# A change to a kernel

A Trainium2 kernel in raw Bass. Each change is traced through the code before it is run; then its result is given, and at the end why.

## The inputs

From the reference program:

~~~python
kernel_name = 'mk_xattn_ffn_d1_seqx_r4_c7e211'
~~~

The reference program's inputs, by name, type and shape:

~~~text
x: float32 [4, 512, 1024]
ctx_4096: float32 [4, 64, 1024]
L0_xattn_Wq: float32 [1536, 1024]
L0_xattn_Wk: float32 [384, 1024]
L0_xattn_Wv: float32 [384, 1024]
L0_xattn_Wo: float32 [1024, 1536]
L0_ffn_w_gate: float32 [2752, 1024]
L0_ffn_w_up: float32 [2752, 1024]
L0_ffn_w_down: float32 [1024, 2752]
~~~

## The kernel

This version passes the check below. Parts that the changes do not touch are left out, as marked.

~~~python
from contextlib import ExitStack
import concourse.bass as bass
from concourse import mybir
ALU = mybir.AluOpType
ACT = mybir.ActivationFunctionType
F32 = mybir.dt.float32
F16 = mybir.dt.float16
BF16 = mybir.dt.bfloat16
AX = mybir.AxisListType
P = 128
B = 4
T = 512
C = 64
S = T + C
D = 1024
KD = D // P
HD = 96
KV = 4
G = 4
H = KV * G
TT = T // P
ST = TT + 1
QC = 3
EPS = 1e-5
W_UP = 2.0 ** 6
O_UP = 2.0 ** 4
SCALE = float(HD) ** -0.5
NG = 3
NS = 4
EV = 16
I = 2752
# ... lines 32 to 35 left out
IC = -(-I // P)
I_LAST = I - (IC - 1) * P
QMAX = 127.0
S_MIN = 1e-8
MAGIC = 1.5 * 2.0 ** 23
TILES = B * TT
UNIT_STEPS = list(range(GU)) + [GU + 1, GU + 3]
NUNIT = GU + DN
def unit_shape(n):
# ... lines 45 to 58 stand in the diff
    return [("WO", kv, t, h) for t in range(TT) for h in range(2)]
# ... lines 60 to 81 stand in the diff
STAGE = stage_plan()
NW = len(STAGE)
def attention_phase(nc, x, ctxT, wqT, wkT, wvT, woT, w_gu, w_dn, x2, inv_d, gu_q, dn_q, s_d):
    uses = bank_plan()
    at = {u: i for i, u in enumerate(uses)}
    NU = len(uses)
    with ExitStack() as ctx:
        def sb(name, shape, dt):
            return ctx.enter_context(nc.sbuf_tensor(name, shape, dt))
# ... lines 91 to 94 left out
        ident = sb("ident", [P, P], F32)
        minus_half = sb("minus_half", [P, TT], F32)
        ident_b = sb("ident_b", [P, P], BF16)
        x_acc = sb("x_acc", [P, TT, D], F32)
        xc = sb("xc", [P, 2, D], F32)
        stats = sb("stats", [P, TT, 2, 6], F32)
        mean_var = sb("mean_var", [P, TT, 2], F32)
        var_eps = sb("var_eps", [P, TT], F32)
        rstd = sb("rstd", [P, TT], F32)
        xnT_hi = sb("xnT_hi", [P, KD, S], F16)
# ... lines 105 to 114 stand in the diff
        wv_lo = sb("wv_lo", [P, 3072], F16)
        q_hi = sb("q_hi", [P, 2, G, T], F16)
        q_lo = sb("q_lo", [P, 2, G, T], F16)
        k_hi = sb("k_hi", [P, KV, S], F16)
        k_lo = sb("k_lo", [P, KV, S], F16)
        v_sb = sb("v_sb", [P, ST, KV, HD + 1], F32)
        p_sb = sb("p_sb", [P, 2, ST, T], F32)
# ... lines 122 to 128 stand in the diff
        w_int = sb("w_int", [P, I], BF16)
        w_t = sb("w_t", [P, IC * P], BF16)
        w_amax = sb("w_amax", [P, 1], F32)
        w_inv = sb("w_inv", [P, 1], F32)
        s_now = sb("s_now", [P, NUNIT], F32)
        mx_parts = sb("mx_parts", [P, TT, G, 2], F32)
        mx = sb("mx", [P, TT, G], F32)
        m_row = sb("m_row", [P, T], F16)
        ps_g = [psum(f"ps_g{i}", [P, 512], F32) for i in range(NG)]
        ps_s = [psum(f"ps_s{i}", [P, 512], F32) for i in range(NS)]
        ps_o = psum("ps_o", [P, 512], F32)
        consts = sem("consts")
        dconsts = sem("dconsts")
        x_in = [sem(f"x_in{i}") for i in range(2)]
        acc_in = sem("acc_in")
        ctx_in_s = sem("ctx_in_s")
        w_in_s = sem("w_in_s")
        w_up = sem("w_up")
        w_out = sem("w_out")
# ... lines 148 to 151 left out
        ln_st = sem("ln_st")
        ln_pow = sem("ln_pow")
        ln_y = sem("ln_y")
        g_done = sem("g_done")
        s_done = sem("s_done")
        p_done = sem("p_done")
        pv_done = sem("pv_done")
        raw_done = sem("raw_done")
        ev_hi = sem("ev_hi")
        ev_lo = sem("ev_lo")
        ctx_hi = sem("ctx_hi")
        ctx_lo = sem("ctx_lo")
        v_done = sem("v_done")
        sum_in = sem("sum_in")
        inv_done = sem("inv_done")
        inv_out = sem("inv_out")
        inv_in = sem("inv_in")
        o_mul = sem("o_mul")
        o_hi_s = sem("o_hi_s")
        o_lo_s = sem("o_lo_s")
        mx_red = sem("mx_red")
        mx_done = sem("mx_done")
        m_neg = sem("m_neg")
# ... lines 175 to 177 left out
        reader = {"T": ev_lo, "K": ev_lo, "Q": ev_lo, "V": v_done, "M": mx_red, "MT": m_neg, "W": w_copied,
                  "WO": acc_done}
        split_kinds = ("T", "K", "Q")
        def kind_uses(kind):
            same = split_kinds if kind in split_kinds else (kind,)
            return [u for u in uses if u[0] in same]
        place = {u: kind_uses(u[0]).index(u) for u in uses}
# ... lines 185 to 196 stand in the diff
                sp.wait_ge(w_out, b * NW + (NW0 + n))
                if STAGE[n][0] == "w":
                    u = STAGE[n][1]
                    rows, cols = unit_shape(u)
                    src = (w_gu[bass.ds(b * (2 * QI) + u * P, rows), :] if u < GU
                           else w_dn[bass.ds(b * (DN * P) + (u - GU) * P, P), :])
                    sp.dma_start(w_in[0:rows, 0:cols], src).then_inc(w_in_s, EV)
                else:
                    kind, k = STAGE[n]
                    sp.dma_start(w_in[:], (wqT if kind == "q" else woT)[k]).then_inc(w_in_s, EV)
            def store_tile(b, u):
                blocks = -(-unit_shape(u)[1] // P)
                last = ("W", u, unit_banks(u) - 1)
# ... lines 210 to 257 stand in the diff
                    if ("MT", j // G + 1) in extra_uses(j):
                        place_maxima(b, j // G + 1)
                sp.dma_start(s_d[bass.ds(b, 1)].rearrange("o p n -> (o p) n"), s_now[:]).then_inc(s_stored, EV)
                for t in range(TT):
                    sp.wait_ge(acc_done, b * NACC + (place[("WO", KV - 1, t, 1)] + 2))
                    sp.dma_start(x2[bass.ds(b * T + t * P, P), :], x_acc[:, t, :]).then_inc(out_s, EV)
# ... lines 264 to 269 stand in the diff
            nc.gpsimd.memset(ident[:], 1.0).then_inc(consts, 1)
            pool.wait_ge(consts, 2)
            nc.gpsimd.affine_select(out=ident[:], in_=ident[:], pattern=[[-1, P]], compare_op=ALU.is_equal,
# ... lines 273 to 308 stand in the diff
                ws = [slice(c * KV * HD + k * HD, c * KV * HD + (k + 1) * HD) for c in range(KD)]
                three(o, [(wk_hi[:, w], wk_lo[:, w], xnT_hi[:, c, s], xnT_lo[:, c, s])
                          for c, w in enumerate(ws)]).then_inc(g_done, 1)
            def v_proj(b, s):
                rows = P if s < TT else C
                o = claim(b, ("V", s))[0:rows, 0:KV * HD]
                t = slice(s * P, s * P + rows)
                ws = [slice(c * KV * HD, (c + 1) * KV * HD) for c in range(KD)]
# ... lines 317 to 332 stand in the diff
                                          start=True, stop=True)
                else:
                    for i in range(TT):
                        mm = nc.tensor.matmul(o[:, i * C:(i + 1) * C], q_hi[0:HD, kv % 2, g, i * P:(i + 1) * P],
                                              k_hi[0:HD, kv, T:S], start=True, stop=True)
                mm.then_inc(g_done, 1)
            def max_rows(b, kv):
                o = claim(b, ("MT", kv))
                pe.wait_ge(mx_done, b * KV + (kv + 1))
# ... lines 342 to 370 stand in the diff
                if g == 0:
                    pe.wait_ge(w_out, b * NW + (NW0 + 1 + STAGE.index(("w", u))))
                for c in range(8 * g, min(8 * g + 8, -(-cols // P))):
                    w = min(P, cols - c * P)
                    at_c = (c - 8 * g) * P
                    mm = nc.tensor.transpose(o[0:w, at_c:at_c + rows], w_int[0:rows, c * P:c * P + w],
                                             ident_b[0:rows, 0:rows])
                mm.then_inc(g_done, 1)
            def out_proj(b, kv, t, h):
                if t == 0 and h == 0:
                    pe.wait_ge(o_lo_s, b * H + (kv + 1) * G)
                    pe.wait_ge(w_out, b * NW + (NW0 + 1 + STAGE.index(("o", kv))))
# ... lines 383 to 416 stand in the diff
        q_pieces = {q: [(q, slice(0, HD), slice(0, HD)), (G - 1, slice(HD, P), slice(32 * q, 32 * q + 32))]
                    for q in range(QC)}
        def head_rows(t_sb, kv, g):
            return t_sb[0:HD, kv % 2, g, :] if g < QC else t_sb[HD:P, kv % 2, :, :]
        def tmp_rows(g):
            return o_tmp[0:HD, 0, :] if g < QC else o_tmp[HD:P, :, :]
        @block.scalar
        def _(act):
            DOWN = 1.0 / W_UP
            def w_split(hi, b, n):
                act.wait_ge(w_in_s, b * (NW * EV) + n * EV)
                nc.scalar.activation(hi, w_in[:], ACT.Copy, scale=W_UP).then_inc(w_up, 1)
            def query_hi(b, kv, q):
# ... lines 430 to 447 stand in the diff
                w = w_in[0:rows, 0:cols]
                nc.scalar.activation(w, w, ACT.Copy, bias=MAGIC, scale=w_inv[0:rows, :]).then_inc(w_up, 1)
            def weights_out(b, u, g):
                rows, cols = unit_shape(u)
                filled(act, b, ("W", u, g))
                if g == 0:
# ... lines 454 to 460 stand in the diff
                if full < blocks:
# ... lines 462 to 470 stand in the diff
                    nc.scalar.activation(p_sb[0:rows, j % 2, t, :], ps_s[i % NS][0:rows, :], ACT.Exp,
# ... lines 472 to 534 stand in the diff
            def w_split(hi, lo, b, n):
# ... lines 536 to 546 stand in the diff
                dve.nop(nofuse=True)
# ... lines 548 to 576 stand in the diff
                    nc.vector.tensor_reduce(mx[:], mx_parts[:], AX.X, ALU.max).then_inc(mx_done, 1)
            def invert(b, j):
                dve.wait_ge(sum_in, b * (H * EV) + (j + 1) * EV)
# ... lines 580 to 591 stand in the diff
                s = s_now[0:rows, u:u + 1]
                first = b * (3 * NUNIT) + 3 * u
                dve.wait_ge(w_in_s, b * (NW * EV) + (NW0 + 1 + STAGE.index(("w", u))) * EV)
                nc.vector.tensor_reduce(w_amax[0:rows, :], w_in[0:rows, 0:cols], AX.X, ALU.max,
                                        apply_absolute_value=True).then_inc(w_small, 1)
                dve.wait_ge(w_small, first + 1)
                if u == 0:
                    dve.wait_ge(s_stored, b * EV + EV)
                nc.vector.tensor_scalar(s, w_amax[0:rows, :], 1.0 / QMAX, S_MIN, ALU.mult, ALU.max).then_inc(w_small, 1)
                dve.wait_ge(w_small, first + 2)
                nc.vector.reciprocal(w_inv[0:rows, :], s).then_inc(w_small, 1)
            def round_off(b, u):
                rows, cols = unit_shape(u)
                dve.wait_ge(w_up, b * NW + (NW0 + 1 + STAGE.index(("w", u))))
                nc.vector.tensor_scalar(w_int[0:rows, 0:cols], w_in[0:rows, 0:cols], MAGIC, None,
                                        ALU.subtract).then_inc(w_out, 1)
            def out_lo(b, j):
                kv, g = j // G, j % G
# ... lines 610 to 678 stand in the diff
    NUSE = QU * B
    TAIL = QI - 512
    with ExitStack() as ctx:
        def sb(name, shape, dt):
            return ctx.enter_context(nc.sbuf_tensor(name, shape, dt))
# ... lines 684 to 688 left out
        ident = sb("ident_h", [P, P], BF16)
        minus_half = sb("minus_half2", [P, 1], F32)
# ... lines 691 to 706 left out
        var_eps = sb("var_eps2", [P, 1], F32)
        rstd = sb("rstd2", [P, 1], F32)
# ... lines 709 to 792 left out
            def power(t):
                pool.wait_ge(x_small, t * NX + 4)
                nc.gpsimd.tensor_tensor(rstd[:], var_eps[:], minus_half[:], ALU.pow).then_inc(x_pow, 1)
# ... lines 796 to 1047 left out
    rows = [[kv * G * HD + (c * HD + i if i < HD else 3 * HD + 32 * c + i - HD) for c in range(QC) for i in range(P)]
            for kv in range(KV)]
# ... lines 1050 to 1069 left out
~~~

## The check

Each version is built for the chip and then run in the instruction-level simulator with its race detector on. The run must end, and the outputs must be finite and agree with the reference within bounds. A version can fail by a data race, a semaphore race, a deadlock, NaN or inf, wrong values, a read of memory that it has not written, or a refusal by the build. The simulator fills memory that was never written with NaN and refuses most reads of bytes that still belong to an earlier tile.

## Change 1, to the kernel above

~~~diff
--- before.py
+++ after.py
@@ -45,14 +45,29 @@
     return (P if n < GU - 1 else GU_LAST, D) if n < GU else (P, I)
 def unit_banks(n):
     return -(-unit_shape(n)[1] // 1024)
+T_STEPS = (9, 10, 11, 12)
+Q0_STEP = 13
+STEPS = H + 3
+PRO = [("T", t, h) for t in range(TT) for h in range(2)] + [("Q", 0, c) for c in range(QC)]
+NPRO = len(PRO)
+def opening():
+    kv_uses = [("K", k, h) for k in range(KV) for h in range(2)] + [("V", s) for s in range(ST)]
+    maxima = [("M", 0, g, t) for g in range(G) for t in range(ST)]
+    uses = kv_uses[:2]
+    for i, u in enumerate(kv_uses[2:]):
+        uses += [u] + maxima[3 * i:3 * i + 3]
+        if u == ("V", 2):
+            uses.append(("MT", 0))
+    return uses
+def max_uses(j):
+    kv, g = j // G, j % G
+    if g in (1, 2) and kv + 1 < KV:
+        return [("M", kv + 1, 2 * (g - 1) + i, t) for i in range(2) for t in range(ST)]
+    return []
 def bank_plan():
-    uses = [("T", t, h) for t in range(TT) for h in range(2)]
-    uses += [("K", k, h) for k in range(KV) for h in range(2)]
-    uses += [("V", s) for s in range(ST)]
-    uses += [("Q", 0, c) for c in range(QC)]
-    uses += [("M", 0, g, t) for g in range(G) for t in range(ST)] + [("MT", 0)]
-    for j in range(H + 2):
-        uses += extra_uses(j)
+    uses = opening()
+    for j in range(STEPS):
+        uses += max_uses(j) + extra_uses(j)
     uses += wo_uses(KV - 1)
     return uses
 def wo_uses(kv):
@@ -60,22 +75,24 @@
 def extra_uses(j):
     kv, g = j // G, j % G
     uses = [("W", n, i) for n, at_step in enumerate(UNIT_STEPS) if at_step == j - 1 for i in range(unit_banks(n))]
-    if kv >= KV:
-        return uses
     if g == 0 and kv + 1 < KV:
         uses += [("Q", kv + 1, c) for c in range(QC)]
-    if g in (1, 2) and kv + 1 < KV:
-        uses += [("M", kv + 1, 2 * (g - 1) + i, t) for i in range(2) for t in range(ST)]
-        if g == 2:
-            uses.append(("MT", kv + 1))
-    if g == 2 and kv >= 1:
+    if g == 3 and kv in (1, 2):
         uses += wo_uses(kv - 1)
+    if j in (H, H + 1):
+        uses += wo_uses(KV - 2)[(j - H) * TT:(j - H + 1) * TT]
+    if j in T_STEPS:
+        uses += [("T", T_STEPS.index(j), h) for h in range(2)]
+    if j == Q0_STEP:
+        uses += [("Q", 0, c) for c in range(QC)]
+    if g == 2 and kv + 1 < KV:
+        uses.append(("MT", kv + 1))
     return uses
-SPLITS = [("q", 1, -1), ("q", 2, 1), ("o", 0, 3), ("q", 3, 5), ("o", 1, 7), ("q", 0, 9), ("o", 2, 11), ("o", 3, 15)]
-NW0 = 3
+SPLITS = [("q", 2, 2), ("o", 0, 3), ("q", 3, 6), ("o", 1, 7), ("q", 0, 10), ("o", 2, 11), ("q", 1, 14), ("o", 3, 15)]
+NW0 = 4
 def stage_plan():
     plan = []
-    for j in range(-1, H):
+    for j in range(H):
         plan += [s[:2] for s in SPLITS if s[2] == j]
         plan += [("w", n) for n, at_step in enumerate(UNIT_STEPS) if at_step == j]
     return plan
@@ -105,10 +122,10 @@
         xnT_lo = sb("xnT_lo", [P, KD, S], F16)
         ctx_in = sb("ctx_in", [P, KD, C], F32)
         w_in = sb("w_in", [P, 3072], F32)
-        wq_hi = sb("wq_hi", [P, 2, 3072], F16)
-        wq_lo = sb("wq_lo", [P, 2, 3072], F16)
-        wo_hi = sb("wo_hi", [P, 3072], F16)
-        wo_lo = sb("wo_lo", [P, 3072], F16)
+        wq_hi = sb("wq_hi", [P, 3072], F16)
+        wq_lo = sb("wq_lo", [P, 3072], F16)
+        wo_hi = sb("wo_hi", [P, 2, 3072], F16)
+        wo_lo = sb("wo_lo", [P, 2, 3072], F16)
         wk_hi = sb("wk_hi", [P, 3072], F16)
         wk_lo = sb("wk_lo", [P, 3072], F16)
         wv_hi = sb("wv_hi", [P, 3072], F16)
@@ -122,7 +139,7 @@
         o_hi = sb("o_hi", [P, 2, QC, T], F16)
         o_lo = sb("o_lo", [P, 2, QC, T], F16)
         o_tmp = sb("o_tmp", [P, QC, T], F32)
-        o_raw = sb("o_raw", [P, T], F32)
+        o_raw = sb("o_raw", [P, 2, T], F32)
         sum_col = sb("sum_col", [P, TT], F32)
         inv_col = sb("inv_col", [P, TT], F32)
         inv_sum = sb("inv_sum", [P, T], F32)
@@ -185,12 +202,16 @@
         count = {kind: len(kind_uses(kind)) for kind in reader}
         NEV, NACC, NM = count["T"], count["WO"], count["M"]
         block = ctx.enter_context(nc.Block())
-        def bank(u):
-            return ps_g[at[u] % NG]
+        def bank(b, u):
+            return ps_g[(PRO.index(u) if b is None else at[u]) % NG]
         def filled(eng, b, u):
-            eng.wait_ge(g_done, b * NU + (at[u] + 2))
+            eng.wait_ge(g_done, PRO.index(u) + 1 if b is None else b * NU + (NPRO + at[u] + 1))
+        def split_no(b, u):
+            return PRO.index(u) + 1 if b is None else b * NEV + (NPRO + place[u] + 1)
+        def tile_no(b, t):
+            return t if b is None else b * TT + (TT + t)
         def split_to(kind, k):
-            return (wq_hi[:, k % 2, :], wq_lo[:, k % 2, :]) if kind == "q" else (wo_hi[:], wo_lo[:])
+            return (wq_hi[:], wq_lo[:]) if kind == "q" else (wo_hi[:, k % 2, :], wo_lo[:, k % 2, :])
         @block.sync
         def _(sp):
             def load_stage(b, n):
@@ -210,48 +231,61 @@
                 sp.wait_ge(w_copied, b * count["W"] + (place[last] + 1))
                 dst = gu_q[bass.ds(b * GU + u, 1)] if u < GU else dn_q[bass.ds(b * DN + (u - GU), 1)]
                 sp.dma_start(dst.rearrange("o p c -> (o p) c"), w_t[:, 0:blocks * P]).then_inc(w_stored, EV)
+            def load_tokens(b, t):
+                if t >= 2:
+                    filled(sp, b, ("T", t - 2, 1))
+                elif b is not None:
+                    sp.wait_ge(g_done, b * NU + NPRO)
+                row = t * P if b is None else ((b + 1) % B) * T + t * P
+                sp.dma_start(xc[:, t % 2, :], x[bass.ds(row, P), :]).then_inc(x_in[t % 2], EV)
             def place_maxima(b, kv):
                 sp.wait_ge(m_neg, b * KV + (kv + 1))
                 sp.dma_start(q_hi[HD:HD + 1, kv % 2, :, :], m_row[0:G, :]).then_inc(m_in, EV)
-            def invert_sums(b, j):
+            def sums_to_columns(b, j):
                 sp.wait_ge(raw_done, b * H + (j + 2))
-                sp.dma_start(sum_col[:], o_raw[HD:HD + 1, :]).then_inc(sum_in, EV)
+                sp.dma_start(sum_col[:], o_raw[HD:HD + 1, j % 2, :]).then_inc(sum_in, EV)
+            def inverses_to_all(b, j):
                 sp.wait_ge(inv_done, b * H + (j + 1))
                 sp.dma_start(inv_d[j], inv_col[:]).then_inc(inv_out, EV)
                 sp.wait_ge(inv_out, b * (H * EV) + (j + 1) * EV)
-                sp.wait_ge(o_mul, b * H + (j + 1))
+                sp.wait_ge(o_mul, b * H + (j + 2))
                 sp.dma_start(inv_sum[0:HD, :], inv_d[j].rearrange("p i -> (p i)").partition_broadcast(HD)).then_inc(
                     inv_in, EV)
             sp.sem_inc(out_s, EV)
             sp.sem_inc(w_stored, EV)
             sp.sem_inc(s_stored, EV)
-            for n, w in enumerate((wkT, wvT, wqT[0])):
-                if n:
-                    sp.wait_ge(w_out, n)
+            load_tokens(None, 0)
+            load_tokens(None, 1)
+            sp.dma_start(w_in[:], wqT[0]).then_inc(w_in_s, EV)
+            sp.dma_start(ctx_in[:], ctxT[0]).then_inc(ctx_in_s, EV)
+            load_tokens(None, 2)
+            load_tokens(None, 3)
+            for n, w in enumerate((wkT, wvT, wqT[1])):
+                sp.wait_ge(w_out, n + 1)
                 sp.dma_start(w_in[:], w).then_inc(w_in_s, EV)
             with sp.Fori(0, B) as b:
-                for t in range(TT):
-                    if t < 2:
-                        sp.wait_ge(g_done, b * NU + 1)
-                    else:
-                        filled(sp, b, ("T", t - 2, 1))
-                    sp.dma_start(xc[:, t % 2, :], x[bass.ds(b * T + t * P, P), :]).then_inc(x_in[t % 2], EV)
-                    if t == 1:
-                        sp.wait_ge(ctx_lo, b + 1)
-                        sp.dma_start(ctx_in[:], ctxT[bass.ds(b, 1)].rearrange("o p k c -> (o p) k c")).then_inc(
-                            ctx_in_s, EV)
-                load_stage(b, 0)
+                place_maxima(b, 0)
                 sp.wait_ge(out_s, b * (EV * TT) + EV)
                 sp.dma_start(x_acc[:], x[bass.ds(b * T, T), :].rearrange("(t p) d -> p t d", p=P)).then_inc(
                     acc_in, EV)
-                place_maxima(b, 0)
-                staged = 1
-                for j in range(H + 1):
+                staged = 0
+                for j in range(STEPS - 1):
+                    if j >= 2:
+                        inverses_to_all(b, j - 2)
                     for _ in [s for s in SPLITS if s[2] == j] + [u for u in UNIT_STEPS if u == j]:
                         load_stage(b, staged)
                         staged += 1
-                    if j:
-                        invert_sums(b, j - 1)
+                    if j == T_STEPS[0] - 2:
+                        load_tokens(b, 0)
+                        load_tokens(b, 1)
+                        sp.wait_ge(ctx_lo, b + 1)
+                        sp.dma_start(ctx_in[:], ctxT[bass.ds((b + 1) % B, 1)].rearrange("o p k c -> (o p) k c")).then_inc(
+                            ctx_in_s, EV)
+                    for t in (2, 3):
+                        if j == T_STEPS[t - 2] + 1:
+                            load_tokens(b, t)
+                    if 1 <= j <= H:
+                        sums_to_columns(b, j - 1)
                     for u, at_step in enumerate(UNIT_STEPS):
                         if at_step == j - 1:
                             store_tile(b, u)
@@ -264,6 +298,9 @@
             sp.wait_ge(s_stored, EV * B + EV)
             sp.wait_ge(w_stored, EV * NUNIT * B + EV)
             sp.wait_ge(out_s, EV * TT * B + EV)
+            for i in range(2):
+                sp.wait_ge(x_in[i], EV * (TT // 2) * (B + 1))
+            sp.wait_ge(ctx_in_s, EV * (B + 1))
         @block.gpsimd
         def _(pool):
             nc.gpsimd.memset(minus_half[:], -0.5).then_inc(consts, 1)
@@ -273,36 +310,42 @@
                                     fill=0.0, base=0, channel_multiplier=1).then_inc(consts, 1)
             pool.wait_ge(consts, 3)
             nc.gpsimd.tensor_copy(ident_b[:], ident[:]).then_inc(consts, 1)
+            def power(b, t):
+                pool.wait_ge(ln_st, tile_no(b, t) * 4 + 4)
+                nc.gpsimd.tensor_tensor(rstd[:, t:t + 1], var_eps[:, t:t + 1], minus_half[:, t:t + 1],
+                                        ALU.pow).then_inc(ln_pow, 1)
+            for t in range(TT):
+                power(None, t)
             with pool.Fori(0, B) as b:
                 for t in range(TT):
-                    pool.wait_ge(ln_st, b * (4 * TT) + (4 * t + 4))
-                    nc.gpsimd.tensor_tensor(rstd[:, t:t + 1], var_eps[:, t:t + 1], minus_half[:, t:t + 1],
-                                            ALU.pow).then_inc(ln_pow, 1)
+                    power(b, t)
         @block.tensor
         def _(pe):
             def claim(b, u):
-                i = at[u] - NG
-                if i >= 0:
-                    v = uses[i]
-                    ahead = 1 if v[0] == "WO" else 0
-                    pe.wait_ge(reader[v[0]], b * count[v[0]] + (place[v] + 1 + ahead))
+                if b is None:
+                    if PRO.index(u) >= NG:
+                        pe.wait_ge(ev_lo, PRO.index(u) - NG + 1)
+                elif at[u] >= NG:
+                    v = uses[at[u] - NG]
+                    before = {"WO": 1, "T": NPRO, "K": NPRO, "Q": NPRO}.get(v[0], 0)
+                    pe.wait_ge(reader[v[0]], b * count[v[0]] + (place[v] + 1 + before))
                 else:
                     pe.wait_ge(acc_done, b * NACC + 1)
-                return bank(u)
+                return bank(b, u)
             def three(o, pairs):
                 for i, (l_hi, l_lo, r_hi, r_lo) in enumerate(pairs):
                     nc.tensor.matmul(o, l_hi, r_hi, start=(i == 0), stop=False)
                     nc.tensor.matmul(o, l_hi, r_lo, start=False, stop=False)
                     mm = nc.tensor.matmul(o, l_lo, r_hi, start=False, stop=(i == len(pairs) - 1))
                 return mm
-            def transposes(b, t):
-                pe.wait_ge(ln_y, b * TT + (t + 1))
-                for h in range(2):
-                    o = claim(b, ("T", t, h))
-                    for i in range(4):
-                        c = (4 * h + i) * P
-                        mm = nc.tensor.transpose(o[:, i * P:(i + 1) * P], xc[:, t % 2, c:c + P], ident[:])
-                    mm.then_inc(g_done, 1)
+            def transposes(b, t, h):
+                if h == 0:
+                    pe.wait_ge(ln_y, tile_no(b, t) + 1)
+                o = claim(b, ("T", t, h))
+                for i in range(4):
+                    c = (4 * h + i) * P
+                    mm = nc.tensor.transpose(o[:, i * P:(i + 1) * P], xc[:, t % 2, c:c + P], ident[:])
+                mm.then_inc(g_done, 1)
             def k_proj(b, k, h):
                 o = claim(b, ("K", k, h))[0:HD, 0:S // 2]
                 s = slice(h * (S // 2), (h + 1) * (S // 2))
@@ -317,16 +360,17 @@
                 three(o, [(xnT_hi[:, c, t], xnT_lo[:, c, t], wv_hi[:, w], wv_lo[:, w])
                           for c, w in enumerate(ws)]).then_inc(g_done, 1)
             def q_proj(b, kv, q):
-                if q == 0:
-                    n = NW0 + 1 + STAGE.index(("q", kv)) if kv else NW0
-                    pe.wait_ge(w_out, b * NW + n)
+                if b is None:
+                    pe.wait_ge(w_out, 1)
+                elif q == 0:
+                    pe.wait_ge(w_out, b * NW + (NW0 if kv == 1 else NW0 + 1 + STAGE.index(("q", kv))))
                 o = claim(b, ("Q", kv, q))
                 ws = [slice(c * QC * P + q * P, c * QC * P + (q + 1) * P) for c in range(KD)]
-                three(o[:], [(wq_hi[:, kv % 2, w], wq_lo[:, kv % 2, w], xnT_hi[:, c, 0:T], xnT_lo[:, c, 0:T])
+                three(o[:], [(wq_hi[:, w], wq_lo[:, w], xnT_hi[:, c, 0:T], xnT_lo[:, c, 0:T])
                              for c, w in enumerate(ws)]).then_inc(g_done, 1)
             def max_scores(b, kv, g, t):
                 if g == 0 and t == 0:
-                    pe.wait_ge(ev_lo, b * NEV + (place[("Q", kv, QC - 1)] + 1))
+                    pe.wait_ge(ev_lo, split_no(b, ("Q", kv, QC - 1) if kv else ("K", 0, 1)))
                 o = claim(b, ("M", kv, g, t))
                 if t < TT:
                     mm = nc.tensor.matmul(o[:], q_hi[0:HD, kv % 2, g, t * P:(t + 1) * P], k_hi[0:HD, kv, 0:T],
@@ -342,29 +386,29 @@
                 for t in range(TT):
                     mm = nc.tensor.transpose(o[0:G, t * P:(t + 1) * P], mx[:, t, :], ident[:])
                 mm.then_inc(g_done, 1)
-            def scores(b, j):
+            def score_tile(b, j, t):
                 kv, g = j // G, j % G
-                if g == 0:
+                if g == 0 and t == 0:
                     pe.wait_ge(m_in, b * (EV * KV) + (kv + 1) * EV)
-                for t in range(ST):
-                    i = j * ST + t
-                    rows = P if t < TT else C
-                    pe.wait_ge(p_done, b * (H * ST) + (i + 1))
-                    o = ps_s[i % NS][0:rows, :]
-                    ks = slice(t * P, t * P + rows)
-                    nc.tensor.matmul(o, k_hi[0:HD + 1, kv, ks], q_hi[0:HD + 1, kv % 2, g, :], start=True, stop=False)
-                    nc.tensor.matmul(o, k_hi[0:HD, kv, ks], q_lo[0:HD, kv % 2, g, :], start=False, stop=False)
-                    nc.tensor.matmul(o, k_lo[0:HD, kv, ks], q_hi[0:HD, kv % 2, g, :], start=False,
-                                     stop=True).then_inc(s_done, 1)
-            def p_times_v(b, j):
+                i = j * ST + t
+                rows = P if t < TT else C
+                pe.wait_ge(p_done, b * (H * ST) + (i + 1))
+                o = ps_s[i % NS][0:rows, :]
+                ks = slice(t * P, t * P + rows)
+                nc.tensor.matmul(o, k_hi[0:HD + 1, kv, ks], q_hi[0:HD + 1, kv % 2, g, :], start=True, stop=False)
+                nc.tensor.matmul(o, k_hi[0:HD, kv, ks], q_lo[0:HD, kv % 2, g, :], start=False, stop=False)
+                nc.tensor.matmul(o, k_lo[0:HD, kv, ks], q_hi[0:HD, kv % 2, g, :], start=False,
+                                 stop=True).then_inc(s_done, 1)
+            def pv_tile(b, j, t):
                 kv = j // G
-                pe.wait_ge(raw_done, b * H + (j + 1))
-                for t in range(ST):
-                    rows = P if t < TT else C
-                    pe.wait_ge(p_done, b * (H * ST) + (NS + j * ST + t + 1))
-                    mm = nc.tensor.matmul(ps_o[0:HD + 1, :], v_sb[0:rows, t, kv, :], p_sb[0:rows, j % 2, t, :],
-                                          start=(t == 0), stop=(t == ST - 1))
-                mm.then_inc(pv_done, 1)
+                rows = P if t < TT else C
+                if t == 0:
+                    pe.wait_ge(raw_done, b * H + (j + 1))
+                pe.wait_ge(p_done, b * (H * ST) + (NS + j * ST + t + 1))
+                mm = nc.tensor.matmul(ps_o[0:HD + 1, :], v_sb[0:rows, t, kv, :], p_sb[0:rows, j % 2, t, :],
+                                      start=(t == 0), stop=(t == ST - 1))
+                if t == ST - 1:
+                    mm.then_inc(pv_done, 1)
             def weight_transposes(b, u, g):
                 rows, cols = unit_shape(u)
                 o = claim(b, ("W", u, g)).bitcast(BF16)
@@ -383,34 +427,35 @@
                 o = claim(b, ("WO", kv, t, h))
                 ts = slice(t * P, (t + 1) * P)
                 ws = [slice(c * D + h * 512, c * D + h * 512 + 512) for c in range(QC)]
-                three(o[:], [(o_hi[:, kv % 2, c, ts], o_lo[:, kv % 2, c, ts], wo_hi[:, w], wo_lo[:, w])
+                three(o[:], [(o_hi[:, kv % 2, c, ts], o_lo[:, kv % 2, c, ts], wo_hi[:, kv % 2, w], wo_lo[:, kv % 2, w])
                              for c, w in enumerate(ws)]).then_inc(g_done, 1)
-            step = {"Q": q_proj, "M": max_scores, "MT": max_rows, "WO": out_proj, "W": weight_transposes}
-            pe.sem_inc(g_done, 1)
+            step = {"T": transposes, "K": k_proj, "V": v_proj, "Q": q_proj, "M": max_scores, "MT": max_rows, "WO": out_proj, "W": weight_transposes}
             pe.sem_inc(pv_done, 2)
             pe.wait_ge(consts, 4)
             pe.wait_ge(dconsts, 2)
+            for u in PRO:
+                if u == ("Q", 0, 0):
+                    pe.wait_ge(ev_lo, 2 * TT)
+                step[u[0]](None, *u[1:])
+            pe.wait_ge(ev_lo, NPRO)
+            pe.wait_ge(w_out, NW0 - 1)
             with pe.Fori(0, B) as b:
-                for t in range(TT):
-                    transposes(b, t)
-                pe.wait_ge(ev_lo, b * NEV + 2 * TT)
-                pe.wait_ge(ctx_lo, b + 2)
-                pe.wait_ge(w_out, b * NW + NW0)
-                for k in range(KV):
-                    for h in range(2):
-                        k_proj(b, k, h)
-                for s in range(ST):
-                    v_proj(b, s)
-                for u in uses:
-                    if u[:2] in (("Q", 0), ("M", 0), ("MT", 0)):
-                        step[u[0]](b, *u[1:])
+                pe.wait_ge(ev_lo, b * NEV + NPRO)
+                pe.wait_ge(ctx_lo, b + 1)
+                for u in opening():
+                    step[u[0]](b, *u[1:])
                 pe.wait_ge(v_done, b * ST + ST)
-                for j in range(H + 2):
-                    if j < H:
-                        scores(b, j)
-                    if 1 <= j <= H:
-                        p_times_v(b, j - 1)
+                for j in range(STEPS):
+                    tiles = [(score_tile, j, t) for t in range(ST)] if j < H else []
+                    tiles += [(pv_tile, j - 1, t) for t in range(ST)] if 1 <= j <= H else []
+                    maxima = max_uses(j)
+                    for i, (tile, head, t) in enumerate(tiles):
+                        tile(b, head, t)
+                        for u in maxima[i:i + 1]:
+                            max_scores(b, *u[1:])
                     for u in extra_uses(j):
+                        if u == ("Q", 0, 0):
+                            pe.wait_ge(ev_lo, split_no(b, ("T", TT - 1, 1)))
                         step[u[0]](b, *u[1:])
                 for u in wo_uses(KV - 1):
                     out_proj(b, *u[1:])
@@ -430,18 +475,18 @@
                 u = ("Q", kv, q)
                 filled(act, b, u)
                 for head, rows, dst in q_pieces[q]:
-                    ins = nc.scalar.activation(q_hi[dst, kv % 2, head, :], bank(u)[rows, :], ACT.Copy, scale=DOWN)
+                    ins = nc.scalar.activation(q_hi[dst, kv % 2, head, :], bank(b, u)[rows, :], ACT.Copy, scale=DOWN)
                 ins.then_inc(ev_hi, 1)
             def neg_max(b, kv):
                 u = ("MT", kv)
                 filled(act, b, u)
                 if kv:
                     act.wait_ge(m_in, b * (EV * KV) + kv * EV)
-                nc.scalar.activation(m_row[0:G, :], bank(u)[0:G, :], ACT.Copy, scale=-1.0).then_inc(m_neg, 1)
+                nc.scalar.activation(m_row[0:G, :], bank(b, u)[0:G, :], ACT.Copy, scale=-1.0).then_inc(m_neg, 1)
             def copy_raw(b, j):
                 act.wait_ge(pv_done, b * H + (j + 3))
                 act.wait_ge(o_mul, b * H + (j + 1))
-                nc.scalar.activation(o_raw[0:HD + 1, :], ps_o[0:HD + 1, :], ACT.Copy).then_inc(raw_done, 1)
+                nc.scalar.activation(o_raw[0:HD + 1, j % 2, :], ps_o[0:HD + 1, :], ACT.Copy).then_inc(raw_done, 1)
             def lift(b, u):
                 rows, cols = unit_shape(u)
                 act.wait_ge(w_small, b * (3 * NUNIT) + 3 * (u + 1))
@@ -454,7 +499,7 @@
                     act.wait_ge(w_stored, b * (NUNIT * EV) + (u + 1) * EV)
                 blocks = min(8, -(-cols // P) - 8 * g)
                 full = min(8, cols // P - 8 * g)
-                o = bank(("W", u, g)).bitcast(BF16)
+                o = bank(b, ("W", u, g)).bitcast(BF16)
                 dst = w_t[:, 8 * g * P:(8 * g + full) * P].rearrange("p (m r) -> p m r", m=full)
                 src = o[:, 0:full * P].rearrange("p (m r) -> p m r", m=full)
                 ins = nc.scalar.activation(dst[:, :, 0:rows], src[:, :, 0:rows], ACT.Copy)
@@ -462,9 +507,10 @@
                     ins = nc.scalar.activation(w_t[0:I_LAST, (IC - 1) * P:IC * P], o[0:I_LAST, full * P:blocks * P],
                                                ACT.Copy)
                 ins.then_inc(w_copied, 1)
-            def exps(b, j):
-                act.wait_ge(pv_done, b * H + (j + 1))
-                for t in range(ST):
+            def exps(b, j, some):
+                if 0 in some:
+                    act.wait_ge(pv_done, b * H + (j + 1))
+                for t in some:
                     rows = P if t < TT else C
                     i = j * ST + t
                     act.wait_ge(s_done, b * (H * ST) + (i + 1))
@@ -472,63 +518,68 @@
                                          scale=SCALE).then_inc(p_done, 1)
             def out_hi(b, j):
                 kv, g = j // G, j % G
-                act.wait_ge(o_mul, b * H + (j + 2))
+                act.wait_ge(o_mul, b * H + (j + 3))
                 if g == 0 and kv >= 2:
                     filled(act, b, ("WO", kv - 2, TT - 1, 1))
                 nc.scalar.activation(head_rows(o_hi, kv, g), tmp_rows(g), ACT.Copy, scale=O_UP).then_inc(o_hi_s, 1)
             act.wait_ge(dconsts, 4)
             act.sem_inc(p_done, NS)
             act.sem_inc(raw_done, 1)
-            w_split(wk_hi[:], 0, 1)
-            w_split(wv_hi[:], 0, 2)
-            w_split(wq_hi[:, 0, :], 0, 3)
+            def tokens_hi(b, t, h):
+                u = ("T", t, h)
+                filled(act, b, u)
+                nc.scalar.activation(xnT_hi[:, 4 * h:4 * h + 4, t * P:(t + 1) * P],
+                                     bank(b, u).rearrange("p (k n) -> p k n", k=4), ACT.Copy).then_inc(ev_hi, 1)
+            def context_hi(n):
+                act.wait_ge(ctx_in_s, n * EV)
+                nc.scalar.activation(xnT_hi[:, :, T:S], ctx_in[:], ACT.Copy).then_inc(ctx_hi, 1)
+            def keys_hi(b, k, h):
+                u = ("K", k, h)
+                filled(act, b, u)
+                nc.scalar.activation(k_hi[0:HD, k, h * (S // 2):(h + 1) * (S // 2)],
+                                     bank(b, u)[0:HD, 0:S // 2], ACT.Copy, scale=DOWN).then_inc(ev_hi, 1)
+            def values(b, s):
+                rows = P if s < TT else C
+                u = ("V", s)
+                filled(act, b, u)
+                nc.scalar.activation(v_sb[0:rows, s, :, 0:HD],
+                                     bank(b, u)[0:rows, 0:KV * HD].rearrange("p (k d) -> p k d", k=KV),
+                                     ACT.Copy, scale=DOWN).then_inc(v_done, 1)
+            step = {"T": tokens_hi, "K": keys_hi, "V": values, "Q": query_hi, "MT": neg_max, "W": weights_out}
+            w_split(wq_hi[:], 0, 1)
+            for u in PRO[:2 * TT]:
+                step[u[0]](None, *u[1:])
+            context_hi(1)
+            w_split(wk_hi[:], 0, 2)
+            for u in PRO[2 * TT:]:
+                step[u[0]](None, *u[1:])
+            w_split(wv_hi[:], 0, 3)
+            w_split(wq_hi[:], 0, 4)
             with act.Fori(0, B) as b:
-                for t in range(TT):
-                    for h in range(2):
-                        u = ("T", t, h)
-                        filled(act, b, u)
-                        nc.scalar.activation(xnT_hi[:, 4 * h:4 * h + 4, t * P:(t + 1) * P],
-                                             bank(u).rearrange("p (k n) -> p k n", k=4), ACT.Copy).then_inc(ev_hi, 1)
-                act.wait_ge(ctx_in_s, b * EV + EV)
-                nc.scalar.activation(xnT_hi[:, :, T:S], ctx_in[:], ACT.Copy).then_inc(ctx_hi, 1)
-                for k in range(KV):
-                    for h in range(2):
-                        u = ("K", k, h)
-                        filled(act, b, u)
-                        nc.scalar.activation(k_hi[0:HD, k, h * (S // 2):(h + 1) * (S // 2)],
-                                             bank(u)[0:HD, 0:S // 2], ACT.Copy, scale=DOWN).then_inc(ev_hi, 1)
-                w_split(split_to("q", 1)[0], b, NW0 + 1)
-                for s in range(ST):
-                    rows = P if s < TT else C
-                    u = ("V", s)
-                    filled(act, b, u)
-                    nc.scalar.activation(v_sb[0:rows, s, :, 0:HD],
-                                         bank(u)[0:rows, 0:KV * HD].rearrange("p (k d) -> p k d", k=KV),
-                                         ACT.Copy, scale=DOWN).then_inc(v_done, 1)
-                for q in range(QC):
-                    query_hi(b, 0, q)
-                neg_max(b, 0)
-                for j in range(H + 2):
+                for u in opening():
+                    if u[0] in step:
+                        step[u[0]](b, *u[1:])
+                for j in range(STEPS):
                     if j < H:
-                        exps(b, j)
-                    if j >= 2:
-                        out_hi(b, j - 2)
+                        exps(b, j, (0, 1))
+                    if j >= 3:
+                        out_hi(b, j - 3)
+                    if j < H:
+                        exps(b, j, (2, 3, 4))
                     if 1 <= j <= H:
                         copy_raw(b, j - 1)
-                    for n, (kind, k, at_step) in enumerate(SPLITS):
+                    for kind, k, at_step in SPLITS:
                         if at_step == j:
-                            if kind == "o" and k:
-                                filled(act, b, ("WO", k - 1, TT - 1, 1))
+                            if kind == "o" and k >= 2:
+                                filled(act, b, ("WO", k - 2, TT - 1, 1))
                             w_split(split_to(kind, k)[0], b, NW0 + 1 + STAGE.index((kind, k)))
                     for u in extra_uses(j):
-                        if u[0] == "Q":
-                            query_hi(b, *u[1:])
-                        elif u[0] == "MT":
-                            neg_max(b, u[1])
-                        elif u[0] == "W":
-                            weights_out(b, *u[1:])
+                        if u[0] in step:
+                            step[u[0]](b, *u[1:])
                     if j in UNIT_STEPS:
                         lift(b, UNIT_STEPS.index(j))
+                    if j == T_STEPS[-1]:
+                        context_hi(b + 2)
         @block.vector
         def _(dve):
             DOWN = 1.0 / W_UP
@@ -536,11 +587,12 @@
                 dve.wait_ge(w_up, b * NW + n)
                 nc.vector.scalar_tensor_tensor(lo, w_in[:], W_UP, hi, ALU.mult, ALU.subtract).then_inc(w_out, 1)
             def low_part(b, u, lo, src, scale, hi):
-                dve.wait_ge(ev_hi, b * NEV + (place[u] + 1))
+                dve.wait_ge(ev_hi, split_no(b, u))
                 nc.vector.scalar_tensor_tensor(lo, src, scale, hi, ALU.mult, ALU.subtract).then_inc(ev_lo, 1)
             def layernorm(b, t):
-                first = b * (4 * TT) + 4 * t
-                dve.wait_ge(x_in[t % 2], b * (EV * TT // 2) + (t // 2 + 1) * EV)
+                first = tile_no(b, t) * 4
+                dve.wait_ge(x_in[t % 2], (t // 2 + 1) * EV if b is None else b * (EV * TT // 2) + (
+                    TT // 2 + t // 2 + 1) * EV)
                 for h in range(2):
                     nc.vector.bn_stats(stats[:, t, h, :], xc[:, t % 2, h * 512:(h + 1) * 512]).then_inc(ln_st, 1)
                 dve.wait_ge(ln_st, first + 2)
@@ -548,29 +600,36 @@
                 nc.vector.bn_aggr(mean_var[:, t, :], stats[:, t, :, :]).then_inc(ln_st, 1)
                 dve.wait_ge(ln_st, first + 3)
                 nc.vector.tensor_scalar(var_eps[:, t:t + 1], mean_var[:, t, 1:2], EPS, None, ALU.add).then_inc(ln_st, 1)
-                dve.wait_ge(ln_pow, b * TT + (t + 1))
+                dve.wait_ge(ln_pow, tile_no(b, t) + 1)
                 nc.vector.tensor_scalar(xc[:, t % 2, :], xc[:, t % 2, :], mean_var[:, t, 0:1], rstd[:, t:t + 1],
                                         ALU.subtract, ALU.mult).then_inc(ln_y, 1)
-            def tokens_lo(b, t):
-                for h in range(2):
-                    u = ("T", t, h)
-                    low_part(b, u, xnT_lo[:, 4 * h:4 * h + 4, t * P:(t + 1) * P],
-                             bank(u).rearrange("p (k n) -> p k n", k=4), 1.0,
-                             xnT_hi[:, 4 * h:4 * h + 4, t * P:(t + 1) * P])
+            def tokens_lo(b, t, h):
+                u = ("T", t, h)
+                low_part(b, u, xnT_lo[:, 4 * h:4 * h + 4, t * P:(t + 1) * P],
+                         bank(b, u).rearrange("p (k n) -> p k n", k=4), 1.0,
+                         xnT_hi[:, 4 * h:4 * h + 4, t * P:(t + 1) * P])
+            def context_lo(n):
+                dve.wait_ge(ctx_hi, n)
+                nc.vector.tensor_tensor(xnT_lo[:, :, T:S], ctx_in[:], xnT_hi[:, :, T:S], ALU.subtract).then_inc(
+                    ctx_lo, 1)
+            def keys_lo(b, k, h):
+                s = slice(h * (S // 2), (h + 1) * (S // 2))
+                u = ("K", k, h)
+                low_part(b, u, k_lo[0:HD, k, s], bank(b, u)[0:HD, 0:S // 2], DOWN, k_hi[0:HD, k, s])
             def query_lo(b, kv, q):
                 u = ("Q", kv, q)
-                dve.wait_ge(ev_hi, b * NEV + (place[u] + 1))
+                dve.wait_ge(ev_hi, split_no(b, u))
                 for head, rows, dst in q_pieces[q]:
-                    ins = nc.vector.scalar_tensor_tensor(q_lo[dst, kv % 2, head, :], bank(u)[rows, :], DOWN,
+                    ins = nc.vector.scalar_tensor_tensor(q_lo[dst, kv % 2, head, :], bank(b, u)[rows, :], DOWN,
                                                          q_hi[dst, kv % 2, head, :], ALU.mult, ALU.subtract)
                 ins.then_inc(ev_lo, 1)
-            def max_part(b, u):
-                _, kv, g, t = u
+            def max_part(b, kv, g, t):
+                u = ("M", kv, g, t)
                 filled(dve, b, u)
                 if t < TT:
-                    nc.vector.tensor_reduce(mx_parts[:, t, g, 0:1], bank(u)[:], AX.X, ALU.max).then_inc(mx_red, 1)
+                    nc.vector.tensor_reduce(mx_parts[:, t, g, 0:1], bank(b, u)[:], AX.X, ALU.max).then_inc(mx_red, 1)
                 else:
-                    nc.vector.tensor_reduce(mx_parts[:, :, g, 1], bank(u)[:, 0:TT * C].rearrange(
+                    nc.vector.tensor_reduce(mx_parts[:, :, g, 1], bank(b, u)[:, 0:TT * C].rearrange(
                         "p (t c) -> p t c", t=TT), AX.X, ALU.max).then_inc(mx_red, 1)
                 if t == TT and g == G - 1:
                     dve.wait_ge(mx_red, b * NM + (place[u] + 1))
@@ -580,12 +639,14 @@
                 nc.vector.reciprocal(inv_col[:], sum_col[:]).then_inc(inv_done, 1)
             def normalise(b, j):
                 dve.wait_ge(inv_in, b * (H * EV) + (j + 1) * EV)
+                if j:
+                    dve.wait_ge(o_lo_s, b * H + j)
                 if j % G < QC:
-                    ins = nc.vector.tensor_tensor(tmp_rows(j % G), o_raw[0:HD, :], inv_sum[0:HD, :], ALU.mult)
+                    ins = nc.vector.tensor_tensor(tmp_rows(j % G), o_raw[0:HD, j % 2, :], inv_sum[0:HD, :], ALU.mult)
                 else:
                     for c in range(QC):
                         r = slice(32 * c, 32 * c + 32)
-                        ins = nc.vector.tensor_tensor(o_tmp[HD:P, c, :], o_raw[r, :], inv_sum[r, :], ALU.mult)
+                        ins = nc.vector.tensor_tensor(o_tmp[HD:P, c, :], o_raw[r, j % 2, :], inv_sum[r, :], ALU.mult)
                 ins.then_inc(o_mul, 1)
             def tile_scale(b, u):
                 rows, cols = unit_shape(u)
@@ -610,69 +671,70 @@
                 dve.wait_ge(o_hi_s, b * H + (j + 1))
                 nc.vector.scalar_tensor_tensor(head_rows(o_lo, kv, g), tmp_rows(g), O_UP, head_rows(o_hi, kv, g),
                                                ALU.mult, ALU.subtract).then_inc(o_lo_s, 1)
-            def add_out(b, u):
-                _, kv, t, h = u
+            def add_out(b, kv, t, h):
+                u = ("WO", kv, t, h)
                 filled(dve, b, u)
                 if kv == 0 and t == 0 and h == 0:
                     dve.wait_ge(acc_in, b * EV + EV)
                 if kv:
                     dve.wait_ge(acc_done, b * NACC + (place[("WO", kv - 1, t, h)] + 2))
                 xs = x_acc[:, t, h * 512:(h + 1) * 512]
-                nc.vector.scalar_tensor_tensor(xs, bank(u)[:], 1.0 / (W_UP * O_UP), xs, ALU.mult,
+                nc.vector.scalar_tensor_tensor(xs, bank(b, u)[:], 1.0 / (W_UP * O_UP), xs, ALU.mult,
                                                ALU.add).then_inc(acc_done, 1)
             nc.vector.memset(k_hi[HD:P, :, :], 1.0).then_inc(dconsts, 1)
             nc.vector.memset(v_sb[:, :, :, HD:HD + 1], 1.0).then_inc(dconsts, 1)
-            dve.sem_inc(ctx_lo, 1)
-            nc.vector.memset(w_t[:], 0.0).then_inc(dconsts, 1)
+            nc.vector.memset(w_t[:].bitcast(F32), 0.0).then_inc(dconsts, 1)
             nc.vector.memset(s_now[:], 1.0).then_inc(dconsts, 1)
-            dve.sem_inc(o_mul, 1)
+            dve.sem_inc(o_mul, 2)
             dve.sem_inc(acc_done, 1)
-            w_split(wk_hi[:], wk_lo[:], 0, 1)
-            w_split(wv_hi[:], wv_lo[:], 0, 2)
-            w_split(wq_hi[:, 0, :], wq_lo[:, 0, :], 0, 3)
+            step = {"T": tokens_lo, "K": keys_lo, "Q": query_lo, "M": max_part, "WO": add_out}
+            layernorm(None, 0)
+            layernorm(None, 1)
+            w_split(wq_hi[:], wq_lo[:], 0, 1)
+            for t in range(TT):
+                for h in range(2):
+                    tokens_lo(None, t, h)
+                if t + 2 < TT:
+                    layernorm(None, t + 2)
+            context_lo(1)
+            w_split(wk_hi[:], wk_lo[:], 0, 2)
+            for u in PRO[2 * TT:]:
+                step[u[0]](None, *u[1:])
+            w_split(wv_hi[:], wv_lo[:], 0, 3)
+            w_split(wq_hi[:], wq_lo[:], 0, 4)
             with dve.Fori(0, B) as b:
-                for t in range(TT + 1):
-                    if t < TT:
-                        layernorm(b, t)
-                    if t:
-                        tokens_lo(b, t - 1)
-                dve.wait_ge(ctx_hi, b + 1)
-                nc.vector.tensor_tensor(xnT_lo[:, :, T:S], ctx_in[:], xnT_hi[:, :, T:S], ALU.subtract).then_inc(
-                    ctx_lo, 1)
-                for k in range(KV):
-                    for h in range(2):
-                        u = ("K", k, h)
-                        s = slice(h * (S // 2), (h + 1) * (S // 2))
-                        low_part(b, u, k_lo[0:HD, k, s], bank(u)[0:HD, 0:S // 2], DOWN, k_hi[0:HD, k, s])
-                w_split(*split_to("q", 1), b, NW0 + 1)
-                for q in range(QC):
-                    query_lo(b, 0, q)
-                for g in range(G):
-                    for t in range(ST):
-                        max_part(b, ("M", 0, g, t))
-                for j in range(H + 2):
-                    if j >= 2:
-                        normalise(b, j - 2)
+                for u in opening():
+                    if u[0] in step:
+                        step[u[0]](b, *u[1:])
+                for j in range(STEPS):
+                    if j >= 3:
+                        normalise(b, j - 3)
+                    if 2 <= j <= H:
+                        invert(b, j - 2)
                     if j - 1 in UNIT_STEPS:
                         round_off(b, UNIT_STEPS.index(j - 1))
-                    if j >= 2:
-                        out_lo(b, j - 2)
+                    for u in max_uses(j)[:ST]:
+                        max_part(b, *u[1:])
+                    if j >= 3:
+                        out_lo(b, j - 3)
+                    for u in max_uses(j)[ST:]:
+                        max_part(b, *u[1:])
                     for kind, k, at_step in SPLITS:
                         if at_step == j:
                             w_split(*split_to(kind, k), b, NW0 + 1 + STAGE.index((kind, k)))
-                    if 1 <= j <= H:
-                        invert(b, j - 1)
+                    if j == H:
+                        invert(b, H - 1)
                     for u in extra_uses(j):
-                        if u[0] == "Q":
-                            query_lo(b, *u[1:])
-                        elif u[0] == "M":
-                            max_part(b, u)
-                        elif u[0] == "WO":
-                            add_out(b, u)
+                        if u[0] in step:
+                            step[u[0]](b, *u[1:])
                     if j in UNIT_STEPS:
                         tile_scale(b, UNIT_STEPS.index(j))
+                    if j + 1 in T_STEPS:
+                        layernorm(b, T_STEPS.index(j + 1))
+                    if j == T_STEPS[-1]:
+                        context_lo(b + 2)
                 for u in wo_uses(KV - 1):
-                    add_out(b, u)
+                    add_out(b, *u[1:])
 def ffn_phase(nc, x2, gu_q, dn_q, s_d, out):
     NR = 4
     QU = 3
~~~

### Trace

1. The hunks, in order.
- Plan functions: adds `opening`, `max_uses`, `T_STEPS`, `Q0_STEP`, `STEPS` = 19 and `PRO` (8 T + 3 Q, `NPRO` = 11); reorders `uses`, `SPLITS` and `STAGE`; sets `NW0` to 4.
- Buffers: `wq_*` becomes single, `wo_*` becomes double, `o_raw` becomes double.
- Helpers `bank`, `filled`, `split_no`, `tile_no`, `split_to`.
- Sync: prologue loads, prefetch of batch `(b+1)%B`, and `invert_sums` split in two.
- Pool: `power` for prologue tiles.
- Tensor: `claim`, prologue, interleaved tiles.
- Scalar and Vector: the same reordering, `o_mul` starting at 2, a bitcast memset.

2. Space. Bytes per partition: xnT 18432, w_in 12288, wq+wo+wk+wv 61440, q 16384, k 9216, v_sb 7760, p_sb 20480, o_hi/lo 12288, o_tmp 6144, o_raw 4096, inv_sum 2048, w_int+w_t 11136, x_acc 16384, xc 8192, ctx_in 2048, identities 768, m_row 1024, stats and small ones about 560. The total is about 210,690. The Trainium skill's SBUF page gives about 208 KiB usable (212,992), so roughly 2.2 KB remains; small alignment pads fit. The wq/wo exchange is neutral and o_raw adds 2048.

3. Do `g_done` numbers match issue order? The PE issues PRO (11), then `opening()` (13 K/V, 20 M, one MT), then per step `max_uses` followed by `extra_uses`, then WO(3). Interleaving issues `maxima[i:i+1]` after tile i. M steps are j = 1, 2, 5, 6, 9, 10, each with 10 tiles for 10 maxima, so none is dropped. `NPRO + at[u] + 1` is exact, and the removed `sem_inc(g_done, 1)` is no longer counted.

4. Bank reuse. Split kinds per batch: 8 K, 12 Q, 8 T, so `NEV` = 28. Before batch 0, `ev_lo` is 11, and `before` is 11 for T, K and Q. ACT and DVE walk the same order as `uses`. A bank read by both engines is serialized by the `ev_hi` wait, so the ACT/DVE collision cannot occur. The first three uses of a batch wait `acc_done >= b*NACC + 1`, meaning every WO of the previous batch; for b = 0 the PE has waited `ev_lo` 11.

5. Prologue. Can it hang? Sync issues x0, x1, wq0 and ctx, then waits T(0,1), `g_done` 2. DVE does layernorm 0 and 1, then the q0 split; the PE runs T0 with free banks. Layernorm 2 needs load 2, which needs only T(0,1). T(1,1) needs `ev_lo` 1, from tokens_lo(0,0), before layernorm 2. Load 3 needs T(1,1). `w_out` runs q0 = 1, k = 2, v = 3, q1 = 4 on both split engines. The q1 split follows Q0's readout on ACT and DVE, so single `wq` is safe. The chain advances to the end.

6. `w_out` in the loop. `STAGE` at each j holds splits, then the unit: 8 + 13 = 21 entries (11 gate-up units as the steps imply, two down units; the defining lines are left out). DVE does round_off of j-1, then the split at j; ACT does the split at j, then lift at j. That is the same order. Q1 needs `b*21 + 4`: for b = 0 the prologue, for b = 1 everything through o3, including q1 split at 14. The other Q splits are at 2, 6, 10, and the uses at 4, 8, 13.

7. Is single `wq` overwritten early? Q1 is at 0 and the split of q2 at 2; Q2 at 4, q3 at 6; Q3 at 8, q0 at 10; Q0 at 13, q1 at 14. Each split comes after `query_hi`/`query_lo` of the prior group on its engine, and those waited for the matmuls. For `wo`, WO runs at 7, 11, 16-17 and the end; o2 at 11 waits WO(0), o3 at 15 waits WO(1). Next batch's o0 comes at step 3, after PE work issued behind WO(3); matmuls complete in program order.

8. Head pipeline. `o_mul` starts at 2. `copy_raw(j)` waits `b*H+j+1`, hence normalise(j-2), the last reader of `o_raw[j%2]`; its sum-row DMA precedes that through `sum_in`, `inv_done` and `inv_in`. `inverses_to_all(j)` waits `j+2`, hence normalise(j-1), freeing `inv_sum`. `out_hi(j)` waits `j+3`, its own normalise. `sum_col` for head j-1 is refilled after `inv_done` of j-2, and `inv_col` is rewritten only after `inv_out`, because sync waits for it before issuing the next sum DMA.

9. Trips by hand. Step 3: sync does inverses(1) needing DVE invert(1), which needed sums(1) issued at sync step 2. normalise(0) needs inverses(0), at sync step 2. Step 16: sync does inverses(14), then sums(15); DVE does invert(14) early and invert(15) later, so no circle. Sync's last j = 17 sends head 15, and DVE j = 18 normalises it. Sixteen increments per batch on each counter.

10. Could maxima lock against out_lo? At j = 5 the DVE reads M0..M4, then waits `o_hi_s`. ACT issues out_hi after exps 0 and 1, which of this step's PE tiles need score tiles 0 and 1 only; PE reaches them before M3 needs M0 read. The remaining exps do not hold out_hi back.

11. Prefetch. Sync j = 7 loads x0 and x1 after `b*NU + NPRO`: all earlier transposes. Load 2 at j = 10 waits T(0,1) of PE step 9, load 3 at j = 11 waits T(1,1) of step 10. Layernorms end DVE steps 8, 9, 10, 11. At j = 10 sync must first load w10, needing the q0 split, which DVE does before layernorm 2. `x_in` thresholds: two loads per slot in the prologue, then `b*32 + (2 + t//2 + 1)*16`. Pool's `tile_no*4 + 4` agrees with four increments. The final waits of 160 and 80 are met.

12. Does prefetch destroy live `xnT`? Token columns last serve Q3 at 8, and T begins at 9 behind it on the PE. Context columns serve K and V in the opening; context_hi/lo write at 12. `ctx_in` is reloaded after `ctx_lo >= b+1` and read at `ctx_in_s (b+2)*16`. PE waits `ctx_lo >= b+1`, one prologue increment plus b.

13. Early Q0 at 13 writes `q_hi[:, 0]`, whose last scores are head 11, step 11. The maximum row for the next batch is placed after MT(0) in the opening. M(0) waits K(0,1)'s split, covering keys 0..575 of group 0, and Q0 was covered by `ev_lo` 11. MT(0) waits `mx_done`, whose 20 maxima are all issued earlier.

14. Operands. `w_t` is 2816 bf16, so the F32 bitcast is 1408 whole words of zero, which the VectorE page allows. `o_raw[r, j%2]` and `inv_sum[r]` start in the same quadrant. `(b + 1) % B` on the loop variable depends on an expression form not otherwise printed; nothing shown refuses it.

15. Weighing. No count disagrees and no waiting cycle appears. The riskiest access is the next batch's tokens written into single `xnT_hi`; it is closed by `filled(act, b, ("T", t, h))`, issued on the PE behind Q3. Remaining doubts are the modulo on a register and unprinted lines. The forecast is a pass.

Verdict before the run: it passes the check (chance of passing: 82 in 100).

### Result

The version passed the check.

## Why change 1 passed

A near version failed with a data race:

~~~text
RaceCondition: Single-core race (core 0)
WRITE(o_tmp) without proper synchronization with prior op READ(o_tmp) which is DVE instruction #309, but this WRITE is only synchronized with DVE instructions through #308.
Prior Instruction I-5225 : DVE TensorScalarPtr wait:S[o_hi_s]>=R[DVE_tmp_5222] out=[dt.float16@o_lo_set+1536:[[3072, 96], [1, 512]]] in=[dt.float32@o_tmp_set:[[1536, 96], [1, 512]], 16, dt.float16@o_hi_set+1536:[[3072, 96], [1, 512]]] op0=AluOpType.mult reverse0=False op1=AluOpType.subtract reverse1=False apply_transpose=False is_tensor_scalar_addr=False is_scalar_tensor_tensor=True is_tensor_tensor_scan=False negate_second_output=False  update:S[o_lo_s]++1
[cut]
~~~

From that version to this one:

~~~diff
--- before.py
+++ after.py
@@ -640,4 +640,6 @@
             def normalise(b, j):
                 dve.wait_ge(inv_in, b * (H * EV) + (j + 1) * EV)
+                if j:
+                    dve.wait_ge(o_lo_s, b * H + j)
                 if j % G < QC:
                     ins = nc.vector.tensor_tensor(tmp_rows(j % G), o_raw[0:HD, j % 2, :], inv_sum[0:HD, :], ALU.mult)
~~~

The place most easily broken is `o_tmp`. Heads with `g < QC` all use `o_tmp[0:HD, 0, :]`, and both `out_lo` (reader) and `normalise` (next writer) run on the Vector engine. In the old loop `invert(b, j - 1)` followed `out_lo(b, j - 2)`, so the `inv_in` wait of the next `normalise` traced back to an increment issued behind that read. In the new loop `invert(b, j - 2)` stands before `out_lo(b, j - 3)`; `inv_in` no longer covers the read.

What covers it now is `if j: dve.wait_ge(o_lo_s, b * H + j)`, met only when `out_lo` of head j-1 has incremented `o_lo_s`.

The near version lacks those two lines, the only difference. Its message names the prior read, I-5225, DVE #309, with `update:S[o_lo_s]++1` and output `o_lo_set+1536`: an `out_lo` with `kv % 2` of 1 and `g` of 0. The write is ordered only through #308. The writer is not printed; likely it is `normalise` of the next head, with head 12 as the likely reader. The rule that decides comes from the message: program order on this engine does not count as ordering. The VectorE page says the same of read-after-write.

The trace in hindsight. The forecast was right, but the trace never closed the deciding risk. Step 8 followed `o_raw`, `inv_sum`, `sum_col` and `inv_col` and left out the reuse of `o_tmp`, where the added `o_lo_s` wait stands; step 15 named `xnT_hi` as riskiest instead.



Recounted: 210,684 bytes of printed tensors (with 13 units in `s_now`; step 2 rounded the small ones up to 560), `NEV` 28, final waits 160 and 80, 1408 words.

Step 6 rested partly on a guess, "11 gate-up units as the steps imply", since the lines giving GU and DN are left out. Step 14's doubt about `(b + 1) % B` is settled for build and simulator: the version passed. The sum in step 2 also holds at build. Behaviour on a chip: not run.

To carry over. When a reordering moves a semaphore-raising instruction ahead of a buffer's last read on the same Vector queue, check whether the next write to that buffer still waits on an increment carried by that read or by a later compute instruction of that queue; if not, it needs such a wait, for instance on the reader's own semaphore, or an explicit drain.
